# A change to a kernel

A Trainium2 kernel in raw Bass. Each change is traced through the code before it is run; then its result is given, and at the end why.

## The inputs

From the reference program:

~~~python
kernel_name = 'mk_xattn_seq_d2_seqx_r4_e4fad8'
~~~

The reference program's inputs, by name, type and shape:

~~~text
x: float32 [4, 512, 320]
ctx_2048: float32 [4, 512, 512]
fside_S_0: float32 [512]
L0_xattn_Wq: float32 [320, 320]
L0_xattn_Wk: float32 [320, 512]
L0_xattn_Wv: float32 [320, 512]
L0_xattn_Wk_ip: float32 [320, 512]
L0_xattn_Wv_ip: float32 [320, 512]
L0_xattn_Wo: float32 [320, 320]
L0_xattn_bo: float32 [320]
L1_xattn_W_q: float32 [320, 320]
L1_xattn_W_k: float32 [512, 320]
L1_xattn_W_v: float32 [512, 320]
L1_xattn_W_k_ip: float32 [512, 320]
L1_xattn_W_v_ip: float32 [512, 320]
L1_xattn_W_out: float32 [320, 320]
L1_xattn_b_out: float32 [320]
~~~

## The kernel

This version passes the check below. Parts that the changes do not touch are left out, as marked.

~~~python
from contextlib import ExitStack
import concourse.bass as bass
from concourse import mybir
ACT = mybir.ActivationFunctionType
ALU = mybir.AluOpType
AX = mybir.AxisListType
F32 = mybir.dt.float32
F32R = mybir.dt.float32r
P = 128
BATCH, S, C, E, T = 4, 512, 320, 512, 512
HEADS, D = 20, 16
TEXT0 = 77
IPN = 4
TEXT1 = T - IPN
SCALE = float(D) ** -0.5
SEM_SCALE = 0.5
EPS = 1e-12
SC = S // P
TB = T // P
EB = E // P
CB = [P, P, C - 2 * P]
CBN = len(CB)
PART = D
SCORE_ROWS = 3 * PART
FULL_ROWS = 2 * SCORE_ROWS
SHIFT_ROW = FULL_ROWS
SHIFT_ROWS = 2
ALL_ROWS = SHIFT_ROW + SHIFT_ROWS
SLOTS = 4
TURNS = HEADS // SLOTS
SLOT_LOADS = 2 * 16
ROW_PARTS = {"q": (0, 0, 1), "k": (0, 1, 0)}
ROW_TARGETS = {"q": ((0, 1), (2,)), "k": ((0, 2), (1,))}
STORES = CBN * 2 * 16
FIRST_LOADS = 2 * 3 * 16
HEAD_LOADS = (TURNS - 1) * SLOT_LOADS
V0W = 2 * (D + 1)
V0S = 2 * V0W
GA = T - P
GV = GA + D
GW = GV + D
GN = TEXT1 - P
OUT1 = 24
A1, V1, NA, NB = 0, IPN, IPN + D, IPN + D + 1
HO = IPN + 2 * D
SZW = IPN + 1
NEXT = (
    [("k0", m, "D") for m in range(CBN)]
    + [("q0", m, "D") for m in range(CBN)]
    + [("v0t", 0, "A")]
    + [("v0i", t, "A") for t in range(TB)]
)
JOBS = (
    [("k1", m, "D") for m in range(CBN)]
    + [("tr0", m, "A") for m in range(CBN)]
# ... lines 56 to 64 left out
LATE = [("g", i) for i in range(TB)] + [("v1", t) for t in range(TB)] + [("ipn", 0), ("vip", 0)]
BETWEEN = [("v0t", 0)] + [("v0i", t) for t in range(TB)] + [("tr1", m) for m in range(CBN)] + [("y", m) for m in range(CBN)]
JOB = {(name, m): k for k, (name, m, _) in enumerate(JOBS)}
FIRST_NEXT = JOB["k0", 0]
FREED_BY = [e for _, _, e in JOBS]
BEFORE = {e: [x for _, _, x in NEXT].count(e) for e in "AD"}
PER_B = {e: FREED_BY.count(e) for e in "AD"}
HIGHS = ("k1", "q1", "k0", "q0")
FIRST = "first"
RING = 4
RING_NEXT = {("k0", 0): 2, ("k0", 1): 3, ("k0", 2): 0, ("q0", 0): 1, ("q0", 1): 2, ("q0", 2): 3}
RING_BEFORE = {("q0", 1): ("k0", 0), ("q0", 2): ("k0", 1)}
WEIGHTS = 16 * (4 + 6 + 2 * CBN + 1)
CREDIT = 8
CREDIT1 = 2 * CREDIT
def build(nc, xT, ctxT, mask, wq0, wk0, wv0, wki0, wvi0, wo0, bo0, wq1, wk1, wv1, wki1, wvi1, wo1, bo1, outT):
    with ExitStack() as ctx:
        def sb(name, shape, dt=F32):
            return ctx.enter_context(nc.sbuf_tensor(name, shape, dt))
        def sem(name):
            return ctx.enter_context(nc.semaphore(name))
        scratch = {n: nc.dram_tensor(f"parts_{n}", [3, TURNS, D, SLOTS, S], F32, kind="Internal").ap()
                   for n in ("k0", "q0", "k1", "q1")}
        vip_dram = nc.dram_tensor("vip_rows", [IPN, C], F32, kind="Internal").ap()
        w_small = {n: sb(f"w_{n}", [P, CBN, C]) for n in ("q0", "o0", "q1", "o1")}
        w_big = {n: sb(f"w_{n}", [P, EB, C]) for n in ("k0", "v0", "ki0", "vi0", "k1", "v1", "ki1", "vi1")}
# ... lines 91 to 93 left out
        x_sb = sb("x_sb", [P, CBN, S])
# ... lines 95 to 97 left out
        ip_shift = sb("ip_shift", [1, T])
# ... lines 99 to 109 left out
        q_slots, k_slots = sb("q_slots", [ALL_ROWS, SLOTS, S], F32R), sb("k_slots", [ALL_ROWS, SLOTS, T], F32R)
        q_slot, k_slot = [[t[:, i, :] for i in range(SLOTS)] for t in (q_slots, k_slots)]
        row_max = [[sb(f"row_max{l}{p}", [P, SC, SHIFT_ROWS if l == 0 else 1], F32R) for p in range(2)] for l in range(2)]
# ... lines 113 to 139 left out
        ps_s = ctx.enter_context(nc.psum_tensor("ps_s", [P, 2, 512], F32))
        ps_t = ctx.enter_context(nc.psum_tensor("ps_t", [P, 2, 512], F32))
        ps_w = [ctx.enter_context(nc.psum_tensor(f"ps_w{i}", [P, 512], F32)) for i in range(2)]
        ps_b = ctx.enter_context(nc.psum_tensor("ps_b", [P, 512], F32))
        ps_m = ctx.enter_context(nc.psum_tensor("ps_m", [P, 512], F32))
# ... lines 145 to 148 left out
        weights0_in = {n: sem(f"weights0_in_{n}") for n in "kqv"}
        weights_in = sem("weights_in")
        filled, built = sem("filled"), sem("built")
        ident_r_in = sem("ident_r_in")
        ip_shift_in, k_rows_in = sem("ip_shift_in"), sem("k_rows_in")
        dve_consts_in = sem("dve_consts_in")
        ctx_in, x_in = sem("ctx_in"), sem("x_in")
        job_done = sem("job_done")
        freed = {"A": sem("freed_by_act"), "D": sem("freed_by_dve")}
        high_in = sem("high_in")
# ... lines 159 to 162 left out
        passed = sem("passed")
# ... lines 164 to 169 left out
        s_half = sem("s_half")
        max_half = sem("max_half")
# ... lines 172 to 192 left out
        def left_out(b, k):
            return b == BATCH - 1 if isinstance(b, int) and k > FIRST_NEXT else False
        def jobs_done(b, k):
            if b is FIRST:
                return k - FIRST_NEXT
            return len(JOBS) * b + k + (0 if left_out(b, k) else len(NEXT))
        def freed_value(b, e, k):
            if b is FIRST:
                return CREDIT + FREED_BY[FIRST_NEXT:k].count(e)
            return PER_B[e] * b + CREDIT + FREED_BY[:k].count(e) + (0 if left_out(b, k) else BEFORE[e])
        def wait_freed(eng, b, name, m):
            k = JOB[name, m]
            e = FREED_BY[k]
            eng.wait_ge(freed[e], freed_value(b, e, k + 1))
        def wait_job(eng, b, name, m):
            eng.wait_ge(job_done, jobs_done(b, JOB[name, m] + 1))
        def bank(name, m):
            if (name, m) in late:
                return late[name, m]
            return ring[RING_NEXT[name, m] if (name, m) in RING_NEXT else JOB[name, m] % RING]
        def run_batches(eng, batch):
            with eng.Fori(0, BATCH - 1) as b:
                batch(b, True)
            batch(BATCH - 1, False)
        def fill0(step, batch, b=FIRST):
            step(batch, -2, SLOTS - 2, -1, False, False, True, b)
            step(batch, -1, SLOTS - 1, -1, False, True, True, b)
        def run_heads0(step, eng, b):
            with eng.Fori(0, TURNS - 1) as turn:
                for k in range(SLOTS):
                    step(b, SLOTS * turn + k, k, turn, True, True, True)
            for k in range(SLOTS):
                step(b, HEADS - SLOTS + k, k, TURNS - 1, True, k < SLOTS - 1, k < SLOTS - 2)
        def run_heads(step, eng, b, after_first=None):
            step(b, -2, SLOTS - 2, -1, False, False, True)
            step(b, -1, SLOTS - 1, -1, False, True, True)
# ... lines 229 to 233 left out
            for k in range(SLOTS):
                step(b, HEADS - SLOTS + k, k, TURNS - 1, True, k < SLOTS - 1, k < SLOTS - 2)
        def load_ctx(eng, batch):
            eng.dma_start(ctx_sb[:, :, :], ctxT[batch, :, :].rearrange("(k p) t -> p k t", p=P)).then_inc(ctx_in, 16)
        def load_x(eng, batch):
            eng.dma_start(x_sb[:, 0:2, :], xT[batch, 0:2 * P, :].rearrange("(k p) s -> p k s", p=P)).then_inc(x_in, 16)
            eng.dma_start(x_sb[0:CB[2], 2, :], xT[batch, 2 * P:C, :]).then_inc(x_in, 16)
        block = ctx.enter_context(nc.Block())
        @block.sync
        def _(sp):
            def load_big(n, src, there):
                sp.dma_start(w_big[n][:, :, :], src.rearrange("(k p) n -> p k n", p=P)).then_inc(there, 16)
            def load_small(n, src, there):
                sp.dma_start(w_small[n][:, 0:2, :], src[0:2 * P, :].rearrange("(k p) n -> p k n", p=P)).then_inc(there, 16)
                sp.dma_start(w_small[n][0:CB[2], 2, :], src[2 * P:C, :]).then_inc(there, 16)
            load_ctx(sp, 0)
            load_big("k0", wk0, weights0_in["k"])
            load_big("ki0", wki0, weights0_in["k"])
            load_x(sp, 0)
            load_small("q0", wq0, weights0_in["q"])
            sp.wait_ge(ip_shift_in, 1)
            for slot in k_slot:
                sp.dma_start(slot[ALL_ROWS - 1:ALL_ROWS, :].bitcast(F32), ip_shift[:, :]).then_inc(k_rows_in, 16)
            load_big("v0", wv0, weights0_in["v"])
            load_big("vi0", wvi0, weights0_in["v"])
            def load_other_weights():
                for n, src in (("k1", wk1), ("ki1", wki1)):
                    load_big(n, src, weights_in)
                load_small("o0", wo0, weights_in)
                load_small("q1", wq1, weights_in)
                for n, src in (("v1", wv1), ("vi1", wvi1)):
                    load_big(n, src, weights_in)
                load_small("o1", wo1, weights_in)
                for l, src in ((0, bo0), (1, bo1)):
                    for m in range(CBN):
                        sp.dma_start(bias_o[l][0:CB[m], m:m + 1], src[m * P:m * P + CB[m], :]).then_inc(weights_in, 16)
                sp.dma_start(mask_sb[:, :], mask).then_inc(weights_in, 16)
            def store(name, m):
                rows = scratch[name].rearrange("i g d k s -> (g d k) i s")[P * m:P * m + CB[m], :, :]
                for part, at in enumerate(ROW_TARGETS[name[0]]):
                    src = parts[name][part].bitcast(F32)[0:CB[m], m, :]
                    dst = rows[:, at[0]:at[-1] + 1:max(at[-1] - at[0], 1), :]
                    sp.dma_start(dst, src.unsqueeze(1).to_broadcast([CB[m], len(at), S])).then_inc(stored[name], 16)
            def first_heads(l, name):
                slots = q_slots if name[0] == "q" else k_slots
                for i, part in enumerate(ROW_PARTS[name[0]]):
                    sp.dma_start(slots[PART * i:PART * i + PART, :, :].bitcast(F32),
                                 parts[name][part].bitcast(F32)[0:D * SLOTS, 0, :]).then_inc(first_in[l], 16)
            def load_slots(b, l, turn, k):
                used = HEADS * b + SLOTS * (turn - 1) + k + 1
                sp.wait_ge(pt_block[l], TB * used + CREDIT1)
                for slot, src in ((q_slot[k], scratch[f"q{l}"]), (k_slot[k], scratch[f"k{l}"])):
                    sp.dma_start(slot[0:SCORE_ROWS, :].bitcast(F32), src[:, turn, :, k, :])\
                        .then_inc(slots_in[l][k], 16)
            def split_and_loaded(b, batch, l, names):
                for name in names:
                    for m in range(CBN):
                        wait_freed(sp, b, name, m)
                        sp.sem_inc(passed, 1)
                        if m == 0:
                            first_heads(l, name)
                        store(name, m)
                if l == 0 and b is not FIRST:
                    store_outputs(b)
                if b is FIRST:
                    load_other_weights()
                for name in names:
                    sp.wait_ge(stored[name], STORES * (batch + 1))
                sp.sem_inc(passed, 1)
                with sp.Fori(0, TURNS - 1) as turn:
                    for k in range(SLOTS):
                        load_slots(batch, l, turn + 1, k)
            def store_outputs(b):
                for m in range(CBN):
                    wait_freed(sp, b, "y", m)
                    sp.sem_inc(passed, 1)
                    sp.dma_start(outT[b, m * P:m * P + CB[m], :], x1_sb[0:CB[m], m, :]).then_inc(y_out, 16)
            def repeat_ip_values(batch):
                sp.wait_ge(vip_stored, 16 * batch + 16)
                for i in range(IPN):
                    sp.dma_start(vip_rep[:, i, :], vip_dram[i:i + 1, :].to_broadcast([P, C])).then_inc(vip_rep_in, 16)
            split_and_loaded(FIRST, 0, 0, ("k0", "q0"))
            with sp.Fori(0, BATCH - 1) as b:
                split_and_loaded(b, b, 1, ("k1", "q1"))
                repeat_ip_values(b)
                split_and_loaded(b, b + 1, 0, ("k0", "q0"))
            split_and_loaded(BATCH - 1, BATCH - 1, 1, ("k1", "q1"))
            repeat_ip_values(BATCH - 1)
            store_outputs(BATCH - 1)
        @block.gpsimd
        def _(pool):
            nc.gpsimd.memset(ident[:, :], 0.0).then_inc(filled, 1)
            nc.gpsimd.memset(ones[:, :], 1.0).then_inc(filled, 1)
            nc.gpsimd.memset(out_all[:, 0:1], 0.0).then_inc(out_moved, CREDIT)
            nc.gpsimd.memset(out_all[:, 1:2], 0.0).then_inc(low_last, CREDIT)
            for i in range(2 * SLOTS):
                nc.gpsimd.memset(out_all[:, 2 + i:3 + i], 0.0).then_inc(slots_in[i // SLOTS][i % SLOTS], CREDIT)
            pool.wait_ge(filled, 2)
            nc.gpsimd.affine_select(out=ident[:, :], in_=ident[:, :], compare_op=ALU.not_equal, fill=1.0, base=0,
                                    pattern=[[-1, P]], channel_multiplier=1).then_inc(built, 1)
            def step0(b, n, k, turn, use, transposed, scores, last=FIRST):
                par = k % 2
                if scores:
                    pool.wait_ge(oT_moved, HEADS * b + n + 1 + CREDIT) if use else None
                    pool.sem_inc(passed, 1)
                    pieces = [(slice(0, 1), slice(0, D), v0_sb[:, 0:1, n + 2, :]),
                              (slice(0, TB), slice(D + 1, 2 * D + 1), v0_sb[:, 1:1 + TB, n + 2, :])]
                    for blocks, cols, src in pieces:
                        last = nc.gpsimd.tensor_copy(v0_slot[par][:, blocks, cols], src)
                    last.then_inc(v0_high, 1)
                    pool.wait_ge(v0_high, HEADS * b + n + 3)
                    pool.sem_inc(passed, 1)
                    for blocks, cols, src in pieces:
                        low = slice(cols.start + V0W, cols.stop + V0W)
                        last = nc.gpsimd.tensor_tensor(v0_slot[par][:, blocks, low], src, v0_slot[par][:, blocks, cols].bitcast(F32),
                                                       ALU.subtract)
                    last.then_inc(v0_in, 1)
                if transposed:
                    pool.wait_ge(pt_block[0], TB * (HEADS * b + n + 1) + TB + CREDIT1)
                    nc.gpsimd.tensor_tensor(probsT_low[1 - par][:, TB - 1, :], probsT[:, TB - 1, :],
                                            probsT_high[1 - par][:, TB - 1, :].bitcast(F32), ALU.subtract).then_inc(low_last, 1)
            def values_of(b, head, par):
                src = v1_sb[:, :, :].rearrange("p t (h d) -> p t h d", d=D)[:, :, head, :]
                nc.gpsimd.tensor_copy(gram[par][:, :, GA:GV], src).then_inc(v_high, 1)
                pool.wait_ge(v_high, HEADS * b + head + 1)
                pool.sem_inc(passed, 1)
                nc.gpsimd.tensor_tensor(gram[par][:, :, GV:GW], src, gram[par][:, :, GA:GV].bitcast(F32), ALU.subtract)\
                    .then_inc(v_in, 1)
            def step1(b, n, k, turn, use, transposed, scores):
                par = k % 2
                g = HEADS * b + n
# ... lines 365 to 380 left out
                if scores:
                    pool.wait_ge(p_chunk, SC * (g + 3) + CREDIT)
                    pool.sem_inc(passed, 1)
                    nc.gpsimd.tensor_copy(sz_all[:, n + 2, :, 0:IPN + 1], sz[par][:, :, 0:IPN + 1]).then_inc(sz_moved, 1)
            wait_freed(pool, FIRST, "v0i", TB - 1)
            pool.sem_inc(passed, 1)
            fill0(step0, 0)
            def batch(b, ahead):
                run_heads0(step0, pool, b)
                def gram_ready():
                    pool.wait_ge(stored["q1"], STORES * (b + 1))
                    wait_freed(pool, b, "v1", TB - 1)
                    pool.sem_inc(passed, 1)
                    values_of(b, 0, 0)
                    wait_freed(pool, b, "g", TB - 1)
                    pool.sem_inc(passed, 1)
                    for i in range(TB):
                        lo = P * max(i, 1) - P
                        nc.gpsimd.tensor_copy(gram[1][:, i, lo:GA], gram[0][:, i, lo:GA])
                    values_of(b, 1, 1)
                run_heads(step1, pool, b, gram_ready)
                if ahead:
                    wait_freed(pool, b, "v0i", TB - 1)
                    pool.sem_inc(passed, 1)
                    fill0(step0, b + 1, b)
            run_batches(pool, batch)
        @block.scalar
        def _(act):
# ... lines 409 to 413 left out
            def high(b, name, m):
                wait_job(act, b, name, m)
                nc.scalar.activation(parts[name][0][0:CB[m], m, :], bank(name, m)[0:CB[m], :],
                                     ACT.Copy).then_inc(high_in, 1)
            def shift(b, l, n, k):
                act.wait_ge(maxT_done[l], HEADS * b + n + 2)
                nc.scalar.activation(q_slot[(k + 1) % SLOTS][SHIFT_ROW:ALL_ROWS, :], ps_m[0:SHIFT_ROWS, :], ACT.Copy)\
                    .then_inc(shift_in[l], 1)
# ... lines 422 to 432 left out
            def step0(b, n, k, turn, use, transposed, scores, last=FIRST):
                par = k % 2
                if transposed and not use:
                    act.wait_ge(stored["k0"], STORES * (b + 1))
                if transposed:
                    expT(b, 0, n, par, 0)
                    expT(b, 0, n, par, 1)
                if use:
                    act.wait_ge(oT_done, HEADS * b + n + 1)
                    nc.scalar.activation(outT0[par], ps_w[par][0:V0S, :], ACT.Copy).then_inc(oT_moved, 1)
                if transposed:
                    expT(b, 0, n, par, 2)
                if scores:
                    shift(b, 0, n + 1, k + 1)
                if transposed:
                    expT(b, 0, n, par, 3)
# ... lines 449 to 481 left out
            def v0_text(b):
                wait_job(act, b, "v0t", 0)
                nc.scalar.activation(v0_sb[0:TEXT0, 0, :, :],
                                     bank("v0t", 0)[0:TEXT0, 0:C].rearrange("p (h d) -> p h d", d=D),
                                     ACT.Copy).then_inc(freed["A"], 1)
            def v0_ip(b, t):
                wait_job(act, b, "v0i", t)
                nc.scalar.activation(v0_sb[:, 1 + t, :, :],
                                     bank("v0i", t)[:, 0:C].rearrange("p (h d) -> p h d", d=D),
                                     ACT.Copy, scale=ip_rows[:, :] if t == 0 else 1.0).then_inc(freed["A"], 1)
            def gram_rows(b, i):
                wait_job(act, b, "g", i)
# ... lines 494 to 499 left out
            def v1_rows(b, t):
                wait_job(act, b, "v1", t)
                nc.scalar.activation(v1_sb[:, t, :], bank("v1", t)[:, 0:C], ACT.Copy).then_inc(freed["A"], 1)
            def move_transposed(b, name):
                for m in range(CBN):
                    wait_job(act, b, name, m)
                    nc.scalar.activation(heads_outT[0:CB[m], m, :], bank(name, m)[0:CB[m], :], ACT.Copy).then_inc(freed["A"], 1)
            def highs(b, name):
                for m in range(CBN):
                    high(b, name, m)
            def batch(b, ahead):
                run_heads0(step0, act, b)
                highs(b, "k1")
                move_transposed(b, "tr0")
                highs(b, "q1")
                def context_done():
                    wait_freed(act, b, "vip", 0)
                    act.dma_start(vip_dram, vip[:, :]).then_inc(vip_stored, 16)
                    if ahead:
                        act.wait_ge(stored["q1"], STORES * (b + 1))
                        load_ctx(act, b + 1)
                        load_x(act, b + 1)
                run_heads(step1, act, b, context_done)
                if ahead:
                    high(b, "k0", 0)
                act.wait_ge(ask_root, b + 1)
                nc.scalar.activation(root[:, :], root[:, :], ACT.Sqrt).then_inc(root_in, 1)
                if ahead:
                    high(b, "k0", 1)
                    high(b, "k0", 2)
                act.wait_ge(ask_exp, b + 1)
                nc.scalar.activation(fused[:, :, :], fused[:, :, :], ACT.Exp).then_inc(exp_in, 1)
                if ahead:
                    highs(b, "q0")
                    v0_text(b)
                    for t in range(TB):
                        v0_ip(b, t)
                move_transposed(b, "tr1")
                if ahead:
                    fill0(step0, b + 1, b)
            highs(FIRST, "k0")
            highs(FIRST, "q0")
            v0_text(FIRST)
            for t in range(TB):
                v0_ip(FIRST, t)
            fill0(step0, 0)
            run_batches(act, batch)
            act.wait_ge(y_out, 16 * CBN * BATCH + 16)
        @block.vector
        def _(dve):
# ... lines 550 to 561 left out
            for slot in k_slot:
                last = nc.vector.memset(slot[SHIFT_ROW:SHIFT_ROW + 1, 0:TEXT0].bitcast(F32), -1.0)
            last.then_inc(ip_shift_in, 1)
            nc.vector.memset(ip_rows[0:TEXT0, :], 0.0)
            for slot in v0_slot:
# ... lines 567 to 570 left out
            for slot in v0_slot:
                last = nc.vector.memset(slot[0:TEXT0, 0, 2 * D + 1:V0W].bitcast(F32), 0.0)
            last.then_inc(dve_consts_in, 1)
            CHAIN0 = 2
            links = [0]
            CHAIN_B = 26
            def link(b, ins):
                links[0] += 1
                ins.then_inc(chain, 1)
                dve.wait_ge(chain, CHAIN_B * b + links[0] + CHAIN0)
            def low(b, name, m):
                wait_job(dve, b, name, m)
                k = HIGHS.index(name) * CBN + m
                dve.wait_ge(high_in, k - 2 * CBN + 1 if b is FIRST else 4 * CBN * b + 2 * CBN + k + 1)
                nc.vector.tensor_tensor(parts[name][1][0:CB[m], m, :], bank(name, m)[0:CB[m], :],
                                        parts[name][0][0:CB[m], m, :].bitcast(F32), ALU.subtract).then_inc(freed["D"], 1)
            def lowT(b, l, n, par, t):
                dve.wait_ge(pt_block[l], TB * (HEADS * b + n + 1) + t + 1 + CREDIT1)
                nc.vector.tensor_tensor(probsT_low[1 - par][:, t, :], probsT[:, t, :], probsT_high[1 - par][:, t, :].bitcast(F32),
                                        ALU.subtract).then_inc(low_block[l], 1)
            def output(b, m):
                wait_job(dve, b, "y", m)
                nc.vector.scalar_tensor_tensor(out=x1_sb[0:CB[m], m, :], in0=bank("y", m)[0:CB[m], :],
                                               scalar=bias_o[1][0:CB[m], m:m + 1], in1=x1_sb[0:CB[m], m, :],
                                               op0=ALU.add, op1=ALU.add).then_inc(freed["D"], 1)
            def step0(b, n, k, turn, use, transposed, scores, last=FIRST):
                par = k % 2
                outputs = transposed and not use and last is not FIRST
                def maxima(half):
                    cs = slice(2 * half, 2 * half + 2)
                    dve.wait_ge(s_half, 2 * (HEADS * b + n + 2) + half + 1)
                    nc.vector.tensor_reduce(out=row_max[0][par][:, cs, 0:1], in_=ps_s[:, :, 0:TEXT0], axis=AX.X, op=ALU.max)
                    nc.vector.tensor_reduce(out=row_max[0][par][:, cs, SHIFT_ROWS - 1:SHIFT_ROWS], in_=ps_s[:, :, TEXT0:T],
                                            axis=AX.X, op=ALU.max).then_inc(max_half, 1)
                if scores:
                    maxima(0)
                if outputs:
                    output(last, 0)
                if transposed and not use:
                    dve.wait_ge(stored["q0"], STORES * (b + 1))
                if transposed:
                    lowT(b, 0, n, par, 0)
                if scores:
                    maxima(1)
                if outputs:
                    output(last, 1)
                if transposed:
                    lowT(b, 0, n, par, 1)
                if outputs:
                    output(last, 2)
                if use:
                    dve.wait_ge(o_done, HEADS * b + n + 1)
                    nc.vector.tensor_reduce(out=o0_all[:, n, :, :],
                                            in_=ps_b[:, 0:SC * V0S].rearrange("p (c a w) -> p c w a", c=SC, a=2),
                                            axis=AX.X, op=ALU.add).then_inc(o_moved, 1)
                if transposed:
                    lowT(b, 0, n, par, 2)
            def step1(b, n, k, turn, use, transposed, scores):
                par = k % 2
                g = HEADS * b + n
                def maxima(c):
                    if c == 0:
                        dve.wait_ge(sz_moved, g + 1) if use else None
                    dve.wait_ge(s_chunk, SC * (g + 2) + c + 1)
                    nc.vector.tensor_copy(sz[par][:, c, 0:IPN], ps_s[:, c % 2, TEXT1:T])
                    nc.vector.tensor_reduce(out=row_max[1][par][:, c, 0:1], in_=ps_s[:, c % 2, 0:TEXT1], axis=AX.X,
                                            op=ALU.max).then_inc(max_chunk, 1)
                out = head_out[par]
                if use:
# ... lines 640 to 683 left out
            def ip_context(b):
                wait_job(dve, b, "ipn", 0)
                nc.vector.tensor_copy(ip_norm2[:, :], bank("ipn", 0)[:, 0:IPN]).then_inc(freed["D"], 1)
                wait_job(dve, b, "vip", 0)
                nc.vector.tensor_copy(vip[:, :], bank("vip", 0)[0:IPN, 0:C]).then_inc(freed["D"], 1)
            def lows(b, name):
                for m in range(CBN):
                    low(b, name, m)
            def batch(b, ahead):
# ... lines 693 to 736 left out
                link(b, last)
                link(b, nc.vector.scalar_tensor_tensor(out=fused[:, :, :], in0=szf[:, :, 0:IPN], scalar=SCALE, in1=fused[:, :, :],
                                                       op0=ALU.mult, op1=ALU.add))
                link(b, nc.vector.tensor_reduce(out=top, in_=fused[:, :, :], axis=AX.X, op=ALU.max))
                nc.vector.tensor_tensor(fused[:, :, :], fused[:, :, :], top.to_broadcast([P, nd, IPN]), ALU.subtract)\
                    .then_inc(ask_exp, 1)
                nc.vector.tensor_tensor(wide[0], o1[:, :, V1:V1 + D], rz.to_broadcast([P, nd, D]), ALU.mult)
                if ahead:
                    low(b, "k0", 1)
                    low(b, "k0", 2)
                dve.wait_ge(exp_in, b + 1)
                link(b, nc.vector.tensor_reduce(out=tot, in_=fused[:, :, :], axis=AX.X, op=ALU.add))
                link(b, nc.vector.reciprocal(tot, tot))
                tot3 = stat[:, :, 6].rearrange("p (h c) -> p h c", c=SC)
                mask3 = mask_sb[:, :].unsqueeze(1).to_broadcast([P, HEADS, SC])
                link(b, nc.vector.tensor_tensor(tot3, tot3, mask3, ALU.mult))
# ... lines 753 to 755 left out
                dve.wait_ge(vip_rep_in, 16 * IPN * (b + 1))
                for i in range(IPN):
                    for c in range(SC):
                        last = nc.vector.tensor_tensor(w4[1][:, :, c, :], f4[:, :, c, i:i + 1].to_broadcast([P, HEADS, D]),
                                                       vr[:, i, :, :], ALU.mult)
                    if ahead and i < 2:
                        for m in ((0,), (1, 2))[i]:
                            low(b, "q0", m)
                    link(b, last)
                    if i < IPN - 1:
                        link(b, nc.vector.tensor_tensor(wide[0], wide[0], wide[1], ALU.add))
                nc.vector.tensor_tensor(by_head, w4[0], w4[1], ALU.add).then_inc(heads_ready, 1)
                assert links[0] <= CHAIN_B, links[0]
                while links[0] < CHAIN_B:
                    link(b, nc.vector.memset(dump[:, 8:9], 0.0))
                if ahead:
                    fill0(step0, b + 1, b)
                else:
                    for m in range(CBN):
                        output(b, m)
            lows(FIRST, "k0")
            lows(FIRST, "q0")
            fill0(step0, 0)
            run_batches(dve, batch)
        @block.tensor
        def _(pe):
            pe.wait_ge(built, 1)
            pe.wait_ge(ident_r_in, 1)
            pe.wait_ge(dve_consts_in, 1)
            pe.wait_ge(k_rows_in, 16 * SLOTS)
            def mm(out, lhsT, rhs, start, stop):
                return nc.tensor.matmul(out, lhsT, rhs, start=start, stop=stop)
            def free_bank(b, name, m):
                k = JOB[name, m]
                if (name, m) in late:
                    jobs = LATE if (name, m) in LATE else BETWEEN
                    i = jobs.index((name, m))
                    if i >= len(late_ring):
                        wait_freed(pe, b, *jobs[i - len(late_ring)])
                elif (name, m) in RING_NEXT:
                    if (name, m) in RING_BEFORE:
                        wait_freed(pe, b, *RING_BEFORE[name, m])
                elif k < RING:
                    for e in "AD":
                        pe.wait_ge(freed[e], freed_value(b, e, 0))
                else:
                    wait_freed(pe, b, *JOBS[k - RING][0:2])
                return bank(name, m)
            def over_e(out, lhs, rhs):
                for e in range(EB):
                    last = mm(out, lhs(e), rhs(e), e == 0, e == EB - 1)
                return last
            def over_c(out, w, m, src):
                for e in range(CBN):
                    last = mm(out, w[0:CB[e], e, m * P:m * P + CB[m]], src[0:CB[e], e, :], e == 0, e == CBN - 1)
                return last
            def scores_chunk(slot, c, out):
                return mm(out, q_slot[slot][0:FULL_ROWS, P * c:P * c + P], k_slot[slot][0:FULL_ROWS, :], True, True)
            def scoresT_block(slot, t, out):
                return mm(out, k_slot[slot][:, P * t:P * t + P], q_slot[slot][:, :], True, True)
            def scoresT_of(l, g, k, t):
                if t == 0:
                    pe.wait_ge(shift_in[l], g + 2)
                pe.wait_ge(pt_block[l], TB * (g + 1) + t - 1 + CREDIT1)
                scoresT_block((k + 1) % SLOTS, t, ps_t[:, t % 2, :]).then_inc(st_block[l], 1)
            def wait_slot(b, l, n, k, turn):
                pe.wait_ge(slots_in[l][(k + 2) % SLOTS], HEAD_LOADS * b + SLOT_LOADS * (turn + (k + 2) // SLOTS) + CREDIT)
            def head_maxT(l, par):
                for c in range(SC):
# ... lines 825 to 828 left out
            def step0(b, n, k, turn, use, transposed, scores, last=FIRST):
                par = k % 2
                g = HEADS * b + n
                def scores_half(half):
                    if half == 0:
                        wait_slot(b, 0, n, k, turn)
                    pe.wait_ge(max_half, 2 * (g + 2) + half + CREDIT)
                    for i in range(2):
                        last = scores_chunk((k + 2) % SLOTS, 2 * half + i, ps_s[:, i, :])
                    last.then_inc(s_half, 1)
                def values_high(t):
                    pe.wait_ge(pt_block[0], TB * g + t + 1 + CREDIT1)
                    mm(ps_w[par][0:V0S, :], v0_slot[par][:, t, :], probsT_high[par][:, t, :], t == 0, False)
                def values_low(t):
                    if t < TB - 1:
                        pe.wait_ge(low_block[0], (TB - 1) * g + t + 1 + CREDIT)
                    else:
                        pe.wait_ge(low_last, g + 1 + CREDIT)
                    return mm(ps_w[par][0:V0S, :], v0_slot[par][:, t, :], probsT_low[par][:, t, :], False, t == TB - 1)
                first, second = not use and not transposed, not use and transposed
                output = second and last is not FIRST
                if first:
                    pe.wait_ge(first_in[0], FIRST_LOADS * (b + 1))
                if scores:
                    scores_half(0)
                if first:
                    values0(last)
                if output:
                    wait_freed(pe, last, "tr1", CBN - 1)
                    by_channels(last, "y", "o1", heads_outT, (0,))
# ... lines 859 to 887 left out
                if scores:
                    pe.wait_ge(max_half, 2 * (g + 3) + CREDIT)
                    head_maxT(0, par)
                if use:
# ... lines 892 to 897 left out
                    last_one.then_inc(o_done, 1)
            def step1(b, n, k, turn, use, transposed, scores):
                par = k % 2
                g = HEADS * b + n
# ... lines 902 to 916 left out
                def scores_of(c):
                    if c == 0:
                        wait_slot(b, 1, n, k, turn)
                    pe.wait_ge(p_chunk, SC * (g + 2) + c - 1 + CREDIT)
                    scores_chunk((k + 2) % SLOTS, c, ps_s[:, c % 2, :]).then_inc(s_chunk, 1)
                first, second = not use and not transposed, not use and transposed
                if first:
# ... lines 924 to 974 left out
                    gram_product(3)
            def ip_context(b):
                pe.wait_ge(ip_sq_in, b + 1)
                over_e(free_bank(b, "ipn", 0)[:, 0:IPN], lambda e: ones[:, :].to_broadcast([P, P]), lambda e: ip_sq[:, e, :]).then_inc(job_done, 1)
                over_e(free_bank(b, "vip", 0)[0:IPN, 0:C], lambda e: ctx_sb[:, e, TEXT1:T], lambda e: w_big["vi1"][:, e, :])\
                    .then_inc(job_done, 1)
            def keys(b, name, split, text):
                for m in range(CBN):
                    out, cols = free_bank(b, name, m), slice(m * P, m * P + CB[m])
                    over_e(out[0:CB[m], 0:text], lambda e: w_big[name][:, e, cols], lambda e: ctx_sb[:, e, 0:text])
                    over_e(out[0:CB[m], text:T], lambda e: w_big[split][:, e, cols], lambda e: ctx_sb[:, e, text:T])\
                        .then_inc(job_done, 1)
            def by_channels(b, name, w, src, ms=range(CBN)):
                for m in ms:
                    over_c(free_bank(b, name, m)[0:CB[m], :], w_small[w], m, src).then_inc(job_done, 1)
            def by_keys(b, name, w, t):
                over_e(free_bank(b, name, t)[:, 0:C], lambda e: ctx_sb[:, e, P * t:P * t + P],
                       lambda e: w_big[w][:, e, :]).then_inc(job_done, 1)
            def gram_of_context(b, i):
                over_e(free_bank(b, "g", i)[:, 0:T - P * i], lambda e: ctx_sb[:, e, P * i:P * i + P],
                       lambda e: ctx_sb[:, e, P * i:T]).then_inc(job_done, 1)
            def queries_keys0(b, batch):
                pe.wait_ge(ctx_in, 16 * batch + 16)
                if b is FIRST:
                    pe.wait_ge(weights0_in["k"], 32)
                keys(b, "k0", "ki0", TEXT0)
                pe.wait_ge(x_in, 32 * batch + 32)
                if b is FIRST:
                    pe.wait_ge(weights0_in["q"], 32)
                by_channels(b, "q0", "q0", x_sb)
            def values0(b):
                if b is FIRST:
                    pe.wait_ge(weights0_in["v"], 32)
                over_e(free_bank(b, "v0t", 0)[0:TEXT0, 0:C], lambda e: ctx_sb[:, e, 0:TEXT0],
                       lambda e: w_big["v0"][:, e, :]).then_inc(job_done, 1)
                for t in range(TB):
                    by_keys(b, "v0i", "vi0", t)
            def transposed_heads(b, name, l):
                pe.wait_ge(heads_ready, 2 * b + l + 1)
                for m in range(CBN):
# ... lines 1015 to 1019 left out
                    last.then_inc(job_done, 1)
            def batch(b, ahead):
                run_heads0(step0, pe, b)
                pe.wait_ge(weights_in, WEIGHTS)
                keys(b, "k1", "ki1", TEXT1)
                transposed_heads(b, "tr0", 0)
                wait_freed(pe, b, "tr0", CBN - 1)
                by_channels(b, "x1", "o0", heads_outT)
                wait_freed(pe, b, "x1", CBN - 1)
                by_channels(b, "q1", "q1", x1_sb)
                def before_use():
                    wait_freed(pe, b, "vip", 0)
                    pe.sem_inc(passed, 1)
                run_heads(step1, pe, b, before_use)
                if ahead:
                    queries_keys0(b, b + 1)
                pe.wait_ge(z_done, SC * HEADS * (b + 1) + CREDIT)
                pe.wait_ge(zb_done, HEADS * (b + 1) + CREDIT)
                if ahead:
                    fill0(step0, b + 1, b)
                    wait_freed(pe, b, "y", CBN - 1)
                else:
                    transposed_heads(b, "tr1", 1)
                    wait_freed(pe, b, "tr1", CBN - 1)
                    by_channels(b, "y", "o1", heads_outT)
            queries_keys0(FIRST, 0)
            fill0(step0, 0)
            run_batches(pe, batch)
def kernel(x, ctx_2048, fside_S_0, L0_xattn_Wq, L0_xattn_Wk, L0_xattn_Wv, L0_xattn_Wk_ip, L0_xattn_Wv_ip, L0_xattn_Wo,
           L0_xattn_bo, L1_xattn_W_q, L1_xattn_W_k, L1_xattn_W_v, L1_xattn_W_k_ip, L1_xattn_W_v_ip, L1_xattn_W_out,
           L1_xattn_b_out):
    import numpy as np
    import concourse.bacc as bacc
    from concourse.bass_utils import run_bass_kernel_spmd
    given = {
        "xT": np.asarray(x).transpose(0, 2, 1),
        "ctxT": np.asarray(ctx_2048).transpose(0, 2, 1),
        "mask": np.asarray(fside_S_0).reshape(SC, P).T,
        "wq0": np.asarray(L0_xattn_Wq).T,
        "wk0": np.asarray(L0_xattn_Wk).T,
        "wv0": np.asarray(L0_xattn_Wv).T,
        "wki0": np.asarray(L0_xattn_Wk_ip).T,
        "wvi0": np.asarray(L0_xattn_Wv_ip).T,
        "wo0": np.asarray(L0_xattn_Wo).T,
        "bo0": np.asarray(L0_xattn_bo).reshape(C, 1),
        "wq1": np.asarray(L1_xattn_W_q),
        "wk1": np.asarray(L1_xattn_W_k),
        "wv1": np.asarray(L1_xattn_W_v),
        "wki1": np.asarray(L1_xattn_W_k_ip),
        "wvi1": np.asarray(L1_xattn_W_v_ip),
        "wo1": np.asarray(L1_xattn_W_out),
        "bo1": np.asarray(L1_xattn_b_out).reshape(C, 1),
    }
    nc = bacc.Bacc("TRN2", target_bir_lowering=False, num_devices=1)
    for name in ("wq0", "wk0", "wki0", "wq1", "wk1", "wki1"):
        w = given[name]
        given[name] = w.reshape(-1, TURNS, SLOTS, D).transpose(0, 1, 3, 2).reshape(-1, C)
    arrays, args = {}, []
    for name, a in given.items():
        a = np.ascontiguousarray(a)
        arrays[f"in_{name}"] = a
        args.append(nc.dram_tensor(f"in_{name}", a.shape, mybir.dt.from_np(a.dtype), kind="ExternalInput").ap())
    out = nc.dram_tensor("outT", [BATCH, C, S], F32, kind="ExternalOutput").ap()
    build(nc, *args, out)
    r = run_bass_kernel_spmd(nc, [arrays], core_ids=[0])
    return np.ascontiguousarray(r.results[0]["outT"].transpose(0, 2, 1))
~~~

## The check

Each version is built for the chip and then run in the instruction-level simulator with its race detector on. The run must end, and the outputs must be finite and agree with the reference within bounds. A version can fail by a data race, a semaphore race, a deadlock, NaN or inf, wrong values, a read of memory that it has not written, or a refusal by the build. The simulator fills memory that was never written with NaN and refuses most reads of bytes that still belong to an earlier tile.

## Change 1, to the kernel above

~~~diff
--- before.py
+++ after.py
@@ -45,8 +45,7 @@
 HO = IPN + 2 * D
 SZW = IPN + 1
 NEXT = (
-    [("k0", m, "D") for m in range(CBN)]
-    + [("q0", m, "D") for m in range(CBN)]
+    [(name, m, "D") for m in range(CBN) for name in ("k0", "q0")]
     + [("v0t", 0, "A")]
     + [("v0i", t, "A") for t in range(TB)]
 )
@@ -69,11 +68,11 @@
 FREED_BY = [e for _, _, e in JOBS]
 BEFORE = {e: [x for _, _, x in NEXT].count(e) for e in "AD"}
 PER_B = {e: FREED_BY.count(e) for e in "AD"}
-HIGHS = ("k1", "q1", "k0", "q0")
+HIGHS = [(name, m) for name in ("k1", "q1") for m in range(CBN)] + [(name, m) for m in range(CBN) for name in ("k0", "q0")]
 FIRST = "first"
 RING = 4
-RING_NEXT = {("k0", 0): 2, ("k0", 1): 3, ("k0", 2): 0, ("q0", 0): 1, ("q0", 1): 2, ("q0", 2): 3}
-RING_BEFORE = {("q0", 1): ("k0", 0), ("q0", 2): ("k0", 1)}
+RING_NEXT = {("k0", 0): 2, ("q0", 0): 3, ("k0", 1): 0, ("q0", 1): 1, ("k0", 2): 2, ("q0", 2): 3}
+RING_BEFORE = {("k0", 2): ("k0", 0), ("q0", 2): ("q0", 0)}
 WEIGHTS = 16 * (4 + 6 + 2 * CBN + 1)
 CREDIT = 8
 CREDIT1 = 2 * CREDIT
@@ -211,9 +210,8 @@
                 return late[name, m]
             return ring[RING_NEXT[name, m] if (name, m) in RING_NEXT else JOB[name, m] % RING]
         def run_batches(eng, batch):
-            with eng.Fori(0, BATCH - 1) as b:
-                batch(b, True)
-            batch(BATCH - 1, False)
+            for b in range(BATCH):
+                batch(b, b < BATCH - 1)
         def fill0(step, batch, b=FIRST):
             step(batch, -2, SLOTS - 2, -1, False, False, True, b)
             step(batch, -1, SLOTS - 1, -1, False, True, True, b)
@@ -251,19 +249,19 @@
             load_big("ki0", wki0, weights0_in["k"])
             load_x(sp, 0)
             load_small("q0", wq0, weights0_in["q"])
-            sp.wait_ge(ip_shift_in, 1)
-            for slot in k_slot:
-                sp.dma_start(slot[ALL_ROWS - 1:ALL_ROWS, :].bitcast(F32), ip_shift[:, :]).then_inc(k_rows_in, 16)
             load_big("v0", wv0, weights0_in["v"])
             load_big("vi0", wvi0, weights0_in["v"])
-            def load_other_weights():
-                for n, src in (("k1", wk1), ("ki1", wki1)):
-                    load_big(n, src, weights_in)
-                load_small("o0", wo0, weights_in)
-                load_small("q1", wq1, weights_in)
-                for n, src in (("v1", wv1), ("vi1", wvi1)):
-                    load_big(n, src, weights_in)
-                load_small("o1", wo1, weights_in)
+            sp.wait_ge(ip_shift_in, 1)
+            sp.dma_start(k_slots[ALL_ROWS - 1:ALL_ROWS, :, :].bitcast(F32),
+                         ip_shift[:, :].unsqueeze(1).to_broadcast([1, SLOTS, T])).then_inc(k_rows_in, 16)
+            for n, src in (("k1", wk1), ("ki1", wki1)):
+                load_big(n, src, weights_in)
+            load_small("o0", wo0, weights_in)
+            load_small("q1", wq1, weights_in)
+            for n, src in (("v1", wv1), ("vi1", wvi1)):
+                load_big(n, src, weights_in)
+            load_small("o1", wo1, weights_in)
+            def load_biases():
                 for l, src in ((0, bo0), (1, bo1)):
                     for m in range(CBN):
                         sp.dma_start(bias_o[l][0:CB[m], m:m + 1], src[m * P:m * P + CB[m], :]).then_inc(weights_in, 16)
@@ -286,17 +284,14 @@
                     sp.dma_start(slot[0:SCORE_ROWS, :].bitcast(F32), src[:, turn, :, k, :])\
                         .then_inc(slots_in[l][k], 16)
             def split_and_loaded(b, batch, l, names):
-                for name in names:
-                    for m in range(CBN):
-                        wait_freed(sp, b, name, m)
-                        sp.sem_inc(passed, 1)
-                        if m == 0:
-                            first_heads(l, name)
-                        store(name, m)
+                for name, m in [job for job in HIGHS if job[0] in names]:
+                    wait_freed(sp, b, name, m)
+                    sp.sem_inc(passed, 1)
+                    if m == 0:
+                        first_heads(l, name)
+                    store(name, m)
                 if l == 0 and b is not FIRST:
                     store_outputs(b)
-                if b is FIRST:
-                    load_other_weights()
                 for name in names:
                     sp.wait_ge(stored[name], STORES * (batch + 1))
                 sp.sem_inc(passed, 1)
@@ -313,13 +308,14 @@
                 for i in range(IPN):
                     sp.dma_start(vip_rep[:, i, :], vip_dram[i:i + 1, :].to_broadcast([P, C])).then_inc(vip_rep_in, 16)
             split_and_loaded(FIRST, 0, 0, ("k0", "q0"))
-            with sp.Fori(0, BATCH - 1) as b:
+            load_biases()
+            for b in range(BATCH):
                 split_and_loaded(b, b, 1, ("k1", "q1"))
                 repeat_ip_values(b)
-                split_and_loaded(b, b + 1, 0, ("k0", "q0"))
-            split_and_loaded(BATCH - 1, BATCH - 1, 1, ("k1", "q1"))
-            repeat_ip_values(BATCH - 1)
-            store_outputs(BATCH - 1)
+                if b < BATCH - 1:
+                    split_and_loaded(b, b + 1, 0, ("k0", "q0"))
+                else:
+                    store_outputs(b)
         @block.gpsimd
         def _(pool):
             nc.gpsimd.memset(ident[:, :], 0.0).then_inc(filled, 1)
@@ -525,20 +521,20 @@
                 act.wait_ge(ask_root, b + 1)
                 nc.scalar.activation(root[:, :], root[:, :], ACT.Sqrt).then_inc(root_in, 1)
                 if ahead:
-                    high(b, "k0", 1)
-                    high(b, "k0", 2)
+                    high(b, "q0", 0)
                 act.wait_ge(ask_exp, b + 1)
                 nc.scalar.activation(fused[:, :, :], fused[:, :, :], ACT.Exp).then_inc(exp_in, 1)
                 if ahead:
-                    highs(b, "q0")
+                    for name, m in HIGHS[2 * CBN + 2:]:
+                        high(b, name, m)
                     v0_text(b)
                     for t in range(TB):
                         v0_ip(b, t)
                 move_transposed(b, "tr1")
                 if ahead:
                     fill0(step0, b + 1, b)
-            highs(FIRST, "k0")
-            highs(FIRST, "q0")
+            for name, m in HIGHS[2 * CBN:]:
+                high(FIRST, name, m)
             v0_text(FIRST)
             for t in range(TB):
                 v0_ip(FIRST, t)
@@ -580,7 +576,7 @@
                 dve.wait_ge(chain, CHAIN_B * b + links[0] + CHAIN0)
             def low(b, name, m):
                 wait_job(dve, b, name, m)
-                k = HIGHS.index(name) * CBN + m
+                k = HIGHS.index((name, m))
                 dve.wait_ge(high_in, k - 2 * CBN + 1 if b is FIRST else 4 * CBN * b + 2 * CBN + k + 1)
                 nc.vector.tensor_tensor(parts[name][1][0:CB[m], m, :], bank(name, m)[0:CB[m], :],
                                         parts[name][0][0:CB[m], m, :].bitcast(F32), ALU.subtract).then_inc(freed["D"], 1)
@@ -593,17 +589,17 @@
                 nc.vector.scalar_tensor_tensor(out=x1_sb[0:CB[m], m, :], in0=bank("y", m)[0:CB[m], :],
                                                scalar=bias_o[1][0:CB[m], m:m + 1], in1=x1_sb[0:CB[m], m, :],
                                                op0=ALU.add, op1=ALU.add).then_inc(freed["D"], 1)
+            def maxima0(b, head, half, par=0):
+                cs = slice(2 * half, 2 * half + 2)
+                dve.wait_ge(s_half, 2 * (HEADS * b + head) + half + 1)
+                nc.vector.tensor_reduce(out=row_max[0][par][:, cs, 0:1], in_=ps_s[:, :, 0:TEXT0], axis=AX.X, op=ALU.max)
+                nc.vector.tensor_reduce(out=row_max[0][par][:, cs, SHIFT_ROWS - 1:SHIFT_ROWS], in_=ps_s[:, :, TEXT0:T],
+                                        axis=AX.X, op=ALU.max).then_inc(max_half, 1)
             def step0(b, n, k, turn, use, transposed, scores, last=FIRST):
                 par = k % 2
                 outputs = transposed and not use and last is not FIRST
-                def maxima(half):
-                    cs = slice(2 * half, 2 * half + 2)
-                    dve.wait_ge(s_half, 2 * (HEADS * b + n + 2) + half + 1)
-                    nc.vector.tensor_reduce(out=row_max[0][par][:, cs, 0:1], in_=ps_s[:, :, 0:TEXT0], axis=AX.X, op=ALU.max)
-                    nc.vector.tensor_reduce(out=row_max[0][par][:, cs, SHIFT_ROWS - 1:SHIFT_ROWS], in_=ps_s[:, :, TEXT0:T],
-                                            axis=AX.X, op=ALU.max).then_inc(max_half, 1)
-                if scores:
-                    maxima(0)
+                if scores and (use or transposed or last is FIRST):
+                    maxima0(b, n + 2, 0, par)
                 if outputs:
                     output(last, 0)
                 if transposed and not use:
@@ -611,7 +607,7 @@
                 if transposed:
                     lowT(b, 0, n, par, 0)
                 if scores:
-                    maxima(1)
+                    maxima0(b, n + 2, 1, par)
                 if outputs:
                     output(last, 1)
                 if transposed:
@@ -740,10 +736,11 @@
                 link(b, nc.vector.tensor_reduce(out=top, in_=fused[:, :, :], axis=AX.X, op=ALU.max))
                 nc.vector.tensor_tensor(fused[:, :, :], fused[:, :, :], top.to_broadcast([P, nd, IPN]), ALU.subtract)\
                     .then_inc(ask_exp, 1)
+                if ahead:
+                    low(b, "q0", 0)
                 nc.vector.tensor_tensor(wide[0], o1[:, :, V1:V1 + D], rz.to_broadcast([P, nd, D]), ALU.mult)
                 if ahead:
                     low(b, "k0", 1)
-                    low(b, "k0", 2)
                 dve.wait_ge(exp_in, b + 1)
                 link(b, nc.vector.tensor_reduce(out=tot, in_=fused[:, :, :], axis=AX.X, op=ALU.add))
                 link(b, nc.vector.reciprocal(tot, tot))
@@ -759,8 +756,10 @@
                         last = nc.vector.tensor_tensor(w4[1][:, :, c, :], f4[:, :, c, i:i + 1].to_broadcast([P, HEADS, D]),
                                                        vr[:, i, :, :], ALU.mult)
                     if ahead and i < 2:
-                        for m in ((0,), (1, 2))[i]:
-                            low(b, "q0", m)
+                        for job in ((("q0", 1),), (("k0", 2), ("q0", 2)))[i]:
+                            low(b, *job)
+                    if ahead and i == 2:
+                        maxima0(b + 1, 0, 0)
                     link(b, last)
                     if i < IPN - 1:
                         link(b, nc.vector.tensor_tensor(wide[0], wide[0], wide[1], ALU.add))
@@ -773,16 +772,12 @@
                 else:
                     for m in range(CBN):
                         output(b, m)
-            lows(FIRST, "k0")
-            lows(FIRST, "q0")
+            for name, m in HIGHS[2 * CBN:]:
+                low(FIRST, name, m)
             fill0(step0, 0)
             run_batches(dve, batch)
         @block.tensor
         def _(pe):
-            pe.wait_ge(built, 1)
-            pe.wait_ge(ident_r_in, 1)
-            pe.wait_ge(dve_consts_in, 1)
-            pe.wait_ge(k_rows_in, 16 * SLOTS)
             def mm(out, lhsT, rhs, start, stop):
                 return nc.tensor.matmul(out, lhsT, rhs, start=start, stop=stop)
             def free_bank(b, name, m):
@@ -849,6 +844,9 @@
                 output = second and last is not FIRST
                 if first:
                     pe.wait_ge(first_in[0], FIRST_LOADS * (b + 1))
+                    wait_freed(pe, last, "q0", 1)
+                if second:
+                    wait_freed(pe, last, "q0", 2)
                 if scores:
                     scores_half(0)
                 if first:
@@ -978,8 +976,8 @@
                 over_e(free_bank(b, "ipn", 0)[:, 0:IPN], lambda e: ones[:, :].to_broadcast([P, P]), lambda e: ip_sq[:, e, :]).then_inc(job_done, 1)
                 over_e(free_bank(b, "vip", 0)[0:IPN, 0:C], lambda e: ctx_sb[:, e, TEXT1:T], lambda e: w_big["vi1"][:, e, :])\
                     .then_inc(job_done, 1)
-            def keys(b, name, split, text):
-                for m in range(CBN):
+            def keys(b, name, split, text, ms=range(CBN)):
+                for m in ms:
                     out, cols = free_bank(b, name, m), slice(m * P, m * P + CB[m])
                     over_e(out[0:CB[m], 0:text], lambda e: w_big[name][:, e, cols], lambda e: ctx_sb[:, e, 0:text])
                     over_e(out[0:CB[m], text:T], lambda e: w_big[split][:, e, cols], lambda e: ctx_sb[:, e, text:T])\
@@ -997,11 +995,13 @@
                 pe.wait_ge(ctx_in, 16 * batch + 16)
                 if b is FIRST:
                     pe.wait_ge(weights0_in["k"], 32)
-                keys(b, "k0", "ki0", TEXT0)
-                pe.wait_ge(x_in, 32 * batch + 32)
-                if b is FIRST:
-                    pe.wait_ge(weights0_in["q"], 32)
-                by_channels(b, "q0", "q0", x_sb)
+                for m in range(CBN):
+                    keys(b, "k0", "ki0", TEXT0, (m,))
+                    if m == 0:
+                        pe.wait_ge(x_in, 32 * batch + 32)
+                        if b is FIRST:
+                            pe.wait_ge(weights0_in["q"], 32)
+                    by_channels(b, "q0", "q0", x_sb, (m,))
             def values0(b):
                 if b is FIRST:
                     pe.wait_ge(weights0_in["v"], 32)
@@ -1043,6 +1043,10 @@
                     wait_freed(pe, b, "tr1", CBN - 1)
                     by_channels(b, "y", "o1", heads_outT)
             queries_keys0(FIRST, 0)
+            pe.wait_ge(built, 1)
+            pe.wait_ge(dve_consts_in, 1)
+            pe.wait_ge(ident_r_in, 1)
+            pe.wait_ge(k_rows_in, 16)
             fill0(step0, 0)
             run_batches(pe, batch)
 def kernel(x, ctx_2048, fside_S_0, L0_xattn_Wq, L0_xattn_Wk, L0_xattn_Wv, L0_xattn_Wk_ip, L0_xattn_Wv_ip, L0_xattn_Wo,
~~~

### Trace

1. Hunks in order.
- `NEXT`: the k0/q0 jobs now alternate: k0 0, q0 0, k0 1, q0 1, k0 2, q0 2. `JOB` and `FREED_BY` follow.
- `HIGHS` becomes a list of (name, m). `RING_NEXT` and `RING_BEFORE` are rewritten.
- `run_batches` and the SP batch loop become Python loops.
- SP: one `k_slots` row DMA replaces four. Large weights load at the start, biases and mask later. Stores follow `HIGHS`.
- ACT and DVE: high/low order changes, and `low` indexes by pair.
- DVE: `maxima0` is hoisted. Half 0 of head 0 of the next batch runs at `i == 2`, and `fill0` skips it.
- PE: constant waits move after `queries_keys0(FIRST, 0)`. `fill0` gets `wait_freed` on q0 1 and q0 2. k0/q0 jobs alternate.

2. Job order against PE. `queries_keys0` issues `keys(..., (m,))`, then `by_channels(..., (m,))`, for m = 0, 1, 2. That is the order of `NEXT`. The middle of `JOBS` is left out; `FIRST_NEXT` and `jobs_done(FIRST, k) = k - FIRST_NEXT` fit it being joined from `NEXT`, but the join line is not printed. On that basis `job_done` for FIRST is 1 for k0 0, 2 for q0 0 and 6 for q0 2, matching six increments.

3. Banks. By position the old ring indices were 2, 3, 0, 1, 2, 3, and the new ones are the same. The fifth job, k0 2, reuses 2 and waits for k0 0. The sixth, q0 2, reuses 3 and waits for q0 0. Does a bank get overwritten while ACT or DVE reads it? `low` waits for `high_in` before its own read and then increments `freed["D"]`, so freed covers both readers. The first four positions carry no wait before or now, with the same bank at each position; the x_in wait only moves earlier. Closed.

4. `high_in` counts. FIRST: k = 6..11 gives k - 6 + 1 = 1..6, and ACT runs `HIGHS[6:]` in that order. Batch 0: k1 0 waits for 7 and q1 2 for 12. k0 0 waits for 0 + 6 + 6 + 1 = 13, q0 0 for 14, q0 2 for 18. ACT emits k1 x3, q1 x3, k0 0, q0 0, then `HIGHS[8:]` = k0 1, q0 1, k0 2, q0 2. Batch 3: k1 0 waits for 36 + 7 = 43 after 6 + 36 = 42 increments. All agree.

5. DVE order of `freed["D"]`. The low of k0 0 is in a left-out part. Then come q0 0 after `ask_exp`, k0 1, q0 1 at i = 0, and k0 2 with q0 2 at i = 1. This is `NEXT` order, so every `wait_freed` names its own job. For FIRST, q0 1 waits for 8 + 4 = 12, which is the fourth low.

6. Does the ACT/DVE exchange deadlock? ACT: root, high q0 0, wait `ask_exp`, Exp, high k0 1 onward. DVE: `ask_exp` is incremented before low q0 0, and q0 0 needs only a high that ACT issues before its wait. Low k0 1 needs a high after Exp, whose wait is already met. PE's q0 2 needs q0 0 freed, already issued. No cycle.

7. The hoisted maxima. DVE at i = 2 waits for `s_half` >= 2 * HEADS * (b + 1) + 1, so 41 for b = 0. PE must reach `scores_half(0)` of `fill0`. Its waits: `first_in[0]` >= 96 * (b + 2), freed q0 1, `wait_slot`, `max_half`, and earlier z_done and zb_done. `first_in` comes from SP after k0 0 and q0 0 are freed, with vip rows repeated before. q0 1 is freed at i = 0, ahead of i = 2. `wait_slot` has turn + (k+2)//4 = -1 + 1 = 0, hence 160-type totals of the previous batches only. `max_half` needs 2 * 20 * (b + 1) + 8, already reached by layer 0. `values0` comes after `scores_half(0)`, so ACT's v0 work is not needed. z_done and zb_done increments are in left-out parts; they count whole heads of step1. Nothing printed puts them after i = 2.

8. Are the maxima run exactly once? In `fill0(step0, 0)` `last is FIRST`, so both halves run. For b + 1 the first step has use and transposed false and last an int, so half 0 is skipped; it was run with par 0, and k = 2 gives par 0. The second step has transposed true and runs. In `run_heads0` use is true. `max_half` order is preserved: half 0, half 1. Is `row_max[0][0]` still being read? Its last reader was layer 0's `head_maxT`, whose PE work precedes the layer 1 jobs that DVE has waited for. `last` in the batch loop is not altered by `maxima0`, so `link(b, last)` still attaches to the multiply, and 26 links stay.

9. PE PSUM in `fill0`. Formerly `first_in[0]` implied lows k0 0..2 and q0 0, meaning ring positions 0 and 1 were free; now it implies only k0 0 and q0 0. Could scores or v0 values overwrite k0 1 or q0 1? The line `wait_freed(pe, last, "q0", 1)` closes this, covering positions 0 and 1 again. Positions 2 and 3 were not covered by `first_in` before either. `head_maxT` waits for both halves of maxima, and half 1 follows all lows on the in-order VectorE. The second step adds q0 2. PE's half 1 waits for `max_half`, so ps_s is not written under the DVE read.

10. SP start. `k_slots[97:98, :, :]` is [1, 4, 512], and the source [1, 512] unsqueezed and broadcast is [1, 4, 512]. A repeated DMA source is allowed, while the destination names each element once. One DMA gives 16, and PE waits for 16. The VectorE memset shown touches row 96, while the DMA writes row 97.

11. Weights. `weights_in`: 4 big, 6 small, 6 bias, 1 mask = 17 * 16 = 272 = `WEIGHTS`. Biases are issued after FIRST's `load_slots` loop; those wait on `pt_block[0]` of layer 0, which PE runs before it waits for `weights_in`. No deadlock. Readers of biases and mask follow a PE job after that wait.

12. Moved PE waits. The k0/q0 products read ctx, x and weights only, each waited for. ACT's first highs no longer follow PE's wait on `dve_consts_in`. Do they meet a memset? The printed Pool and VectorE memsets at the start touch ident, ones, out_all, slots, ip_rows and v0_slot, not the parts of k0 and q0; part of the constants and the allocation of parts is left out. `first_heads` follows a VectorE low, which follows VectorE's own memsets in its strict FIFO. Scores, shifts and v0 use come after the four waits.

13. Unrolling. `left_out` is true only for b = 3, as before, since that call already had an int. `links` must already be reset per traced batch, as the assert at 26 held over two tracings. `split_and_loaded` for l = 1 keeps k1 then q1. For l = 0, k0 0's `first_heads` precedes q0 0's, and the `stored` count of 96 per name is kept. Slots are overwritten only after k0 0 is freed, which follows all layer 1 score products on PE.

14. Weighing. No fault is found in the printed lines. The riskiest new access is the early score product and its maxima at i = 2, closed by `wait_freed(pe, last, "q0", 1)` and the `s_half` wait. What remains open is unseen aliasing of parts and the join of `JOBS`. The forecast is a pass.

Verdict before the run: it passes the check (chance of passing: 84 in 100).

### Result

The version passed the check. It also gave the right result on a Trainium2 chip.

## Why change 1 passed

A near version failed with a data race:

~~~text
PsumBankConflict: PSUM bank conflict (core 0): PE WRITE(ps_s) and the earlier Activation READ(ps_s) both use PSUM bank 0, partitions 0-31, and nothing orders them: the earlier instruction is Activation instruction #9 and engine PE is only synchronized with Activation instructions through #8.
Prior Instruction I-3275 : ACT Activation wait:S[job_done]>=3 out=[dt.float32r@probsT_high0_set+512:[[2048, 128], [1, 512]]] in=[dt.float32@ps_s_set:[[1024, 128], [1, 512]], 0, 1, 0] func=ActivationFunctionType.Copy  update:S[high_in]++1
[cut]
~~~

From that version to this one:

~~~diff
--- before.py
+++ after.py
@@ -845,4 +845,7 @@
                 if first:
                     pe.wait_ge(first_in[0], FIRST_LOADS * (b + 1))
+                    wait_freed(pe, last, "q0", 1)
+                if second:
+                    wait_freed(pe, last, "q0", 2)
                 if scores:
                     scores_half(0)
~~~

The weak place is PE's first `scores_half(0)` in `fill0`, which writes `ps_s`. The old order was three k0 jobs, then q0. `first_in[0]` followed the low of q0 0, so all k0 jobs and q0 0, which include the users of ring entries 0 and 1, were already freed. With the jobs alternating, `first_in[0]` follows only k0 0 and q0 0, while `RING_NEXT` gives entries 0 and 1 to k0 1 and q0 1.

The near version lacked both added `wait_freed` lines. Its message names a PE write of `ps_s` against an Activation read that waits for `job_done` >= 3. The third FIRST job is k0 1, so ring entry 0 is bank 0 of `ps_s`. `wait_freed(pe, last, "q0", 1)` waits for freed["D"] = 12 in the FIRST case: four lows, each after its high, so both readers of k0 1 and q0 1 are done.

The wait on q0 2 likely guards entries 2 and 3 before PE writes `ps_t`; it was not run alone, and the ring's definition is not printed.

The deciding rule is that two engines must be ordered on one PSUM bank and quadrant. The message applies it, and the Trainium skill's PSUM page says such a collision raises an error and can return wrong data. The chip run gave the right result.

The trace in hindsight. The forecast was right. Step 9 decided it: it asked whether scores could overwrite k0 1 or q0 1 and closed this with `wait_freed(pe, last, "q0", 1)`, the line whose absence the near run exposes.

Step 7 is false in "160-type totals of the previous batches only": `wait_slot` gives 128 * 1 + 32 * 0 + 8 = 136 for batch 1.

Step 7's z_done and zb_done, step 2's join of `JOBS`, step 12's allocation of parts and step 13's reset of `links` rested on left-out lines. The pass answers these doubts for the simulator. The near message also shows that the high half of k0 lies in `probsT_high0_set`, the aliasing step 14 left open.

To carry over. When jobs that share a ring of PSUM banks are reordered, list for each later writer of those banks which job its existing wait now proves finished, and compare that with the job that now occupies the bank.
